# Gated sparse-attention layer with windowed and compressed branches plus quantised FFN

A Trainium2 kernel in raw Bass, and a series of changes to it. Each change is traced through the code, then its result is given.

Each engine runs its own instruction stream, and hand-placed semaphores are all that order the streams. A prologue normalises the input, projects the first head pair, builds the gates in `sig` and runs the FFN; then 16 head pairs follow, 14 of them in a seven-trip `Fori` of two `pair` bodies. Projection, gate, FFN and some transpose results pass through two PSUM banks, `ring[0]` and `ring[1]`: the tensor engine fills a bank and raises `filled[b]`, the scalar or vector engine evacuates it and raises `emptied[b]`, and `ring_wait_free` holds the next fill back until `emptied[b]` reaches its ordinal minus one. Each pair with `prep` also projects the next pair into the other slot of `kz`, `q_T` and `v_tok`. The scalar engine computes the exponentials, the vector engine the scores and row scales, and the pool engine the probability scaling, weight splits and constants.

## The inputs

The reference program's inputs, by name, type and shape:

~~~text
L0_attn_inp: float32 [1, 1024, 256]
L0_attn_rms_w: float32 [256]
L0_attn_w_qkv: float32 [256, 6144]
L0_attn_k_pos: float32 [32, 64, 64]
L0_attn_v_pos: float32 [32, 64, 64]
L0_attn_kc_w: float32 [32, 64, 64, 64]
L0_attn_kc_b: float32 [32, 64]
L0_attn_vc_w: float32 [32, 64, 64, 64]
L0_attn_vc_b: float32 [32, 64]
L0_attn_mem_kv: float32 [2, 32, 4, 64]
L0_attn_w_comb: float32 [256, 96]
L0_attn_b_comb: float32 [96]
L0_attn_w_out: float32 [2048, 256]
L0_ffn_w1: float32 [1024, 256]
L0_ffn_b1: float32 [1024]
L0_ffn_w2: float32 [256, 1024]
L0_ffn_b2: float32 [256]
~~~

## The kernel

This version passes the check below. Parts that the changes do not touch are left out, as marked.

~~~python
from contextlib import ExitStack
import concourse.bass as bass
from concourse import mybir
F32 = mybir.dt.float32
F32R = mybir.dt.float32r
ALU = mybir.AluOpType
ACT = mybir.ActivationFunctionType
AX = mybir.AxisListType
P = 128
S, DIM, H, DH = 1024, 256, 32, 64
W = 128
CBS = 64
NB = S // CBS
T = S // P
KT = DIM // P
NP = H // 2
DFF = 1024
FT = DFF // P
SCALE = DH ** -0.5
NEG = -1e30
LN_EPS, RMS_EPS, Q_EPS = 1e-5, 1.1920929e-07, 1e-8
ROUND = 1.5 * 2 ** 23
PRO_ITEMS = ([f"{n}{j}" for n in ("xr", "pos") for j in range(4)] + ["k0", "k1", "v0", "v1"]
             + [f"xn{j}" for j in range(4)] + ["q0", "q1", "t0", "t1", "g0", "g1"]
             + [f"{n}{j}" for n in ("w1", "w2") for j in range(4)])
FFN_ITEMS = [f"h{g}_{f}" for g in range(2) for f in range(FT)]
FFN_OUT = [f"f{g}_{j}" for g in range(2) for j in range(2)]
ORDER = PRO_ITEMS + [x for g in range(2) for x in FFN_ITEMS[g * FT:(g + 1) * FT] + FFN_OUT[g * 2:g * 2 + 2]]
RING0 = len(ORDER)
PAIR_ITEMS = ["k0", "k1", "v0", "v1", "q0", "q1", "c0", "c1", "t0", "t1"]
RING_PER_PAIR = len(PAIR_ITEMS)
assert RING0 % 2 == 0 and all(int(x[-1]) % 2 == n % 2 for n, x in enumerate(ORDER))
def layer(nc, inp, rms_w, w_qkv, k_pos, v_pos, kc_w, kc_b, vc_w, vc_b, w_comb, b_comb, w_out,
          w1, b1, w2, b2, out):
    with ExitStack() as ctx:
        def sb(name, shape, dtype=F32, at=ctx):
            return at.enter_context(nc.sbuf_tensor(name, shape, dtype))
        def sem(name):
            return ctx.enter_context(nc.semaphore(name))
# ... lines 40 to 59 left out
        kz.append([kqv1[:, 0], kqv1[:, 1]])
        q_T = [sb("q_T0", [P, S]), kqv1[:, 2]]
        v_T = sb("v_T", [P, S])
        v_tok = [sb("v_tok0", [P, T, P]), kqv1[:, 3].rearrange("p (t n) -> p t n", t=T)]
        kvb = sb("kvb", [P, CBS, 64])
# ... lines 65 to 87 left out
        c_r = sb("c_r", [P, T * 2])
        c_g = sb("c_g", [P, T * 2])
        pc_T = sb("pc_T", [P, S], F32R)
        conv_s = sb("conv_s", [P, P])
        ck_bd = sb("ck_bd", [P, 2 * NB])
        cv_f = sb("cv_f", [P, P])
        cv_bd = sb("cv_bd", [P, P], F32R)
        ident = sb("ident", [P, P])
        sel = sb("sel", [P, 64])
        sel_v = sb("sel_v", [P, 3, 32])
        ones = sb("ones", [P, P])
        mask_l = sb("mask_l", [P, 2, W])
        mask_c = sb("mask_c", [P, T, NB])
        block_m = sb("block_m", [P, 2, DH])
        rms_c = sb("rms_c", [P, KT])
        b1_c = sb("b1_c", [P, FT])
        b2_r = sb("b2_r", [P, DIM])
        bc_r = sb("bc_r", [P, 3 * H])
        wcomb = sb("wcomb", [P, KT, 3 * H])
        stat = sb("stat", [P, 8, T])
        wstat = sb("wstat", [P, 12])
        sig = sb("sig", [P, T, 3 * H])
        xr = xc = xr_xn
        w1_s = raw[:, 0:2048].rearrange("p (j c) -> p j c", j=FT)
        w2_s = raw[:, 2048:4096].rearrange("p (j f) -> p j f", j=2)
        pos_raw = raw[:, 4096:6144].rearrange("p (h d) -> p h d", h=H)
        w_abs = s_neg[:].rearrange("p a b c -> p (a b c)")
        g_f = s_neg[:].rearrange("p a b c -> p (a b c)").rearrange("p (a n) -> p a n", a=2)
        bn = sb("bn", [P, T, 6])
        mv = sb("mv", [P, T, 2])
        bank = [ctx.enter_context(nc.psum_tensor(f"bank{n}", [P, 512], F32)) for n in range(8)]
        ring, p_conv, p_sim, p_pt, p_o, p_y = bank[0:2], bank[2], bank[3:5], bank[5], bank[6], bank[7]
        ck_ps = p_conv[:, 128:160]
        cv_ps = p_conv[0:96, 192:256]
        csim_ps = p_conv[:, 256:512].rearrange("p (b h n) -> p b h n", b=T, h=2)
        x_in = [sem(f"x_in{g}") for g in range(4)]
        rms_in, small_in, w12_in, pos_in = sem("rms_in"), sem("small_in"), sem("w12_in"), sem("pos_in")
        proj_in = [sem(f"proj_in{s}") for s in range(2)]
        conv_in = [sem(f"conv_in{s}") for s in range(2)]
        bias_in = [sem(f"bias_in{s}") for s in range(2)]
        outw_in = [sem(f"outw_in{s}") for s in range(2)]
        consts = sem("consts")
        xr_ready, xn_ready = sem("xr_ready"), sem("xn_ready")
        rt_in, rt_out = sem("rt_in"), sem("rt_out")
# ... lines 132 to 134 left out
        wscale, w2q_ready, b2_added = sem("wscale"), sem("w2q_ready"), sem("b2_added")
        glog, gexp, gates = sem("glog"), sem("gexp"), sem("gates")
        filled = [sem(f"ring_filled{n}") for n in range(2)]
        emptied = [sem(f"ring_emptied{n}") for n in range(2)]
        bd2_ready, bd_ready, conv_done, conv_evac = sem("bd2_ready"), sem("bd_ready"), sem("conv_done"), sem("conv_evac")
        sel_done, ckcv, csim_done = sem("sel_done"), sem("ckcv"), sem("csim_done")
        csim_read, cs_ready, ce_ready, pc_ready = sem("csim_read"), sem("cs_ready"), sem("ce_ready"), sem("pc_ready")
# ... lines 142 to 150 left out
        FREE_SIM, FREE_EXP, FREE_PT, FREE_PV, FREE_Y, FREE_BANK = 2, 4, 4, 2, 3, 1
        def wait_filled(eng, k):
            eng.wait_ge(filled[k % 2], k // 2 + 1)
        def pro(name):
            return ORDER.index(name)
        class Pair:
            def __init__(self, i, s):
                self.i, self.s, self.p = i, s, i * 2 + s
                self.nxt = None if s == -1 else (1 - s)
                self.nxt_use = i + s
            def ordinal_last(self, name):
                return self.p * (RING_PER_PAIR // 2) + (RING0 // 2 + 1)
            def ordinal(self, name):
                return self.p * (RING_PER_PAIR // 2) + (RING0 // 2 + PAIR_ITEMS.index(name) // 2 + 1)
        def ring_wait_free(pe, b, ordinal):
            pe.wait_ge(emptied[b], ordinal - 1)
        block = ctx.enter_context(nc.Block())
        @block.sync
        def _(sp):
            def load_proj(q, s):
                for kt in range(KT):
                    sp.dma_start(proj_w[s][:, kt], w_qkv[kt * P:(kt + 1) * P].rearrange("c (j n) -> c j n", j=3)[:, :, bass.ds(q * P, P)]).then_inc(proj_in[s], 16)
            def load_conv(q, s):
                for kv, src in enumerate((kc_w, vc_w)):
                    for h in range(2):
                        sp.dma_start(conv_w[s][64 * h:64 * h + 64, kv],
                                     src[bass.ds(q * 2 + h, 1)].rearrange("a o i t -> (a i) o t")).then_inc(conv_in[s], 16)
            def load_bias(q, s):
                for kv, src in enumerate((kc_b, vc_b)):
                    for h in range(2):
                        r = 32 * kv + 16 * h
                        sp.dma_start(conv_b[s][r:r + 16, 64 * kv:64 * kv + 64],
                                     src[bass.ds(q * 2 + h, 1)].broadcast_to([16, DH])).then_inc(bias_in[s], 16)
            def load_outw(q, s):
                sp.dma_start(out_w[s][:], w_out[bass.ds(q * P, P)]).then_inc(outw_in[s], 16)
# ... lines 186 to 197 left out
            load_conv(0, 0)
            sp.wait_ge(consts, 1)
            load_bias(0, 0)
            load_outw(0, 0)
            load_proj(1, 1)
            load_bias(1, 1)
            load_outw(1, 1)
            sp.wait_ge(filled[1], pro("f1_1") // 2 + 1)
            load_conv(1, 1)
            def pair(i, s):
                p = i * 2 + s
                sp.wait_ge(filled[1], p * (RING_PER_PAIR // 2) + (RING0 // 2 - 2))
                load_proj(p + 2, s)
                sp.wait_ge(conv_evac, p + 1)
                load_conv(p + 2, s)
                load_bias(p + 2, s)
                sp.wait_ge(y_done, p * 4 + (FREE_Y + 4))
                load_outw(p + 2, s)
            with sp.Fori(0, NP // 2 - 1) as i:
                pair(i, 0)
                pair(i, 1)
            for m in range(4):
                sp.wait_ge(y_added, 4 * (NP - 1) + m + 1 + FREE_BANK)
                sp.dma_start(out[0, 256 * m:256 * m + 256].rearrange("(b p) c -> p b c", p=P),
                             acc[:, 2 * m:2 * m + 2]).then_inc(stored, 16)
            sp.wait_ge(stored, 64)
        @block.gpsimd
        def _(pool):
            n = [0]
            def link(ins):
                n[0] += 1
                ins.then_inc(pch, 1)
                pool.wait_ge(pch, n[0])
            for s in range(2):
                link(pool.memset(conv_b[s][:], 0.0))
            pool.sem_inc(consts, 1)
            link(pool.memset(ident[:], 0.0))
            link(pool.affine_select(out=ident[:], in_=ident[:], compare_op=ALU.not_equal, fill=1.0, base=0,
                                    pattern=[[-1, P]], channel_multiplier=1))
            pool.sem_inc(consts, 1)
            link(pool.memset(ones[:], 1.0))
            def split_weights(slot, use, q):
                split_high(slot, use, 0)
                split_high(slot, use, 1)
                split_low(slot, q, 0)
                split_low(slot, q, 1)
            def split_high(slot, use, kt):
                if kt == 0:
                    pool.wait_ge(proj_in[slot], (use + 1) * 32)
                    pool.sem_inc(split_begun, 1)
                pool.tensor_copy(out=pw_h[:, kt], in_=proj_w[slot][:, kt]).then_inc(w_split, 1)
            def split_low(slot, q, kt):
                pool.wait_ge(w_split, q * 4 + (kt + 2))
                pool.tensor_tensor(out=pw_l[:, kt], in0=proj_w[slot][:, kt], in1=pw_h[:, kt], op=ALU.subtract).then_inc(w_split, 1)
                if kt == KT - 1:
                    pool.wait_ge(w_split, q * 4 + 4)
            split_weights(0, 0, 0)
            link(pool.memset(kz[0][0][64:128], 0.0))
            link(pool.memset(kz[0][1][0:64], 0.0))
            link(pool.memset(kvb[:], 0.0))
            pool.sem_inc(consts, 1)
            link(pool.memset(mask_l[:], 0.0))
            link(pool.memset(mask_c[:], 0.0))
# ... lines 261 to 269 left out
            for part in range(3):
                for sign in (1, -1):
                    link(pool.affine_select(out=block_m[32 * part:32 * part + 32], in_=block_m[32 * part:32 * part + 32],
                                            compare_op=ALU.is_ge, fill=0.0, base=15 if sign < 0 else 0,
                                            pattern=[[-16 * sign, 2], [0, DH]], channel_multiplier=sign))
            link(pool.memset(ck_bd[:], 0.0))
            link(pool.memset(cv_f[:], 0.0))
            link(pool.tensor_copy(out=cv_bd[:], in_=cv_f[:]))
            pool.tensor_copy(out=pc_T[:].rearrange("p (b n) -> p b n", b=T), in_=cv_f[:].unsqueeze(1).broadcast_to([P, T, P])).then_inc(consts, 1)
            pool.sem_inc(sim_read, FREE_SIM)
            pool.sem_inc(exp_done, FREE_EXP)
# ... lines 281 to 285 left out
            def build(q, slot, kv):
                for h in range(2):
                    r = slice(64 * h, 64 * h + 64)
                    src = (kz[slot][h] if kv == 0 else v_T)[r, 0:512].rearrange("p (n t) -> p t n", t=CBS)
                    pos = pos_T[r, bass.ds(q, 1), kv].rearrange("p a t -> p (a t)").unsqueeze(2).broadcast_to([64, CBS, NB // 2])
                    c = 32 * kv + 16 * h
                    pool.tensor_tensor(out=kvb[r, :, c:c + NB // 2], in0=src, in1=pos, op=ALU.add).then_inc(bd_ready, 1)
                    pool.wait_ge(bd_ready, q * 4 + (2 * kv + h + 1))
# ... lines 294 to 307 left out
            build(0, 0, 1)
            pool.wait_ge(filled[1], pro("q1") // 2 + 1)
            split_weights(1, 0, 1)
            for b in range(2):
                pool.wait_ge(filled[b], pro(f"h1_{FT - 2 + b}") // 2 + 1)
            link(pool.memset(kz[1][0][64:128], 0.0))
            link(pool.memset(kz[1][1][0:64], 0.0))
            pool.sem_inc(consts, 1)
            def pair(i, s, prep, split):
                pr = Pair(i, s)
                def scale(b):
                    lo = 0 if b else W
                    pool.wait_ge(r_ready, pr.p * T + (b + 1))
                    pool.tensor_tensor(out=prob[:, b % 4, :, lo:], in0=prob[:, b % 4, :, lo:],
                                       in1=rloc[:, b].unsqueeze(2).broadcast_to([P, 2, 2 * W - lo]), op=ALU.mult).then_inc(p_ready, 1)
                scale(0)
                if prep:
                    pool.wait_ge(conv_done, pr.p + 1)
                    pool.wait_ge(emptied[0], pr.ordinal("k0"))
                    build(pr.p + 1, pr.nxt, 0)
                    pool.wait_ge(emptied[0], pr.ordinal("v0"))
                    build(pr.p + 1, pr.nxt, 1)
                for b in range(1, T):
                    scale(b)
                    if split and b == 2:
                        pool.wait_ge(filled[1], pr.ordinal("q1"))
                    if split and b in (2, 3):
                        split_high(s, i + 1, b - 2)
                    if split and b in (4, 5):
                        split_low(s, pr.p + 2, b - 4)
# ... lines 338 to 343 left out
        def _(pe):
            cnt = [0]
            def item_pro(name, fn):
                k = pro(name)
                if k >= 2:
                    pe.wait_ge(emptied[k % 2], k // 2)
                fn(ring[k % 2]).then_inc(filled[k % 2], 1)
            def tr4(blocks, idn=None):
                def f(ps):
                    for j, a in enumerate(blocks):
                        w = a.shape[0]
                        last = pe.transpose(ps[:, j * w:(j + 1) * w], a, ident[0:w, 0:w])
                    return last
                return f
            def project(j, half):
                def f(ps):
                    parts = [(w, x, kt) for kt in range(KT) for w, x in ((pw_h, xr_h), (pw_l, xr_h), (pw_h, xr_l))]
                    for n, (w, x, kt) in enumerate(parts):
                        last = pe.matmul(ps[:], w[:, kt, j, :], x[:, kt, half * 512:half * 512 + 512],
                                         start=(n == 0), stop=(n == len(parts) - 1))
                    return last
                return f
            def v_back(half):
                return tr4([v_T[:, (4 * half + j) * P:(4 * half + j + 1) * P] for j in range(4)])
            def conv(slot, t0, t1):
                for t in range(t0, t1):
                    g = 64 * (t % 2)
                    last = pe.matmul(p_conv[g:g + 64, 0:128], kvb[:, t, :],
                                     conv_w[slot][:, :, :, t].rearrange("p a o -> p (a o)"),
                                     start=(t < 2), stop=(t >= CBS - 2), skip_group_check=True)
                return last
            pe.wait_ge(consts, 2)
            for kt in range(KT):
                for half in range(2):
# ... lines 378 to 401 left out
                def f(ps, g=g):
                    for j in range(4):
                        for kt in range(KT):
                            last = pe.matmul(ps[:, j * 96:(j + 1) * 96], xr_T[:, kt, (4 * g + j) * P:(4 * g + j + 1) * P],
                                             wcomb[:, kt], start=(kt == 0), stop=(kt == KT - 1))
                    return last
# ... lines 408 to 419 left out
                    def f(ps, g=g, ft=ft):
                        for kt in range(KT):
                            for x in (xn_h, xn_l):
                                last = pe.matmul(ps[:], w1_T[:, kt, ft * P:(ft + 1) * P], x[:, kt, g * 512:g * 512 + 512],
                                                 start=(kt == 0 and x is xn_h), stop=(kt == KT - 1 and x is xn_l))
                        return last
                    item_pro(f"h{g}_{ft}", f)
                for j in range(2):
                    def f(ps, g=g, j=j):
                        for m in range(2):
                            for ft in range(FT):
                                if j == m == 0:
                                    pe.wait_ge(g_split, FT * g + ft + 1)
                                for x in (g_h, g_l):
                                    last = pe.matmul(ps[:, m * DIM:(m + 1) * DIM], x[:, ft, (2 * j + m) * P:(2 * j + m + 1) * P],
                                                     w2_T[:, ft], start=(ft == 0 and x is g_h), stop=(ft == FT - 1 and x is g_l))
                        return last
                    item_pro(f"f{g}_{j}", f)
            pe.wait_ge(bd_ready, 4)
            pe.wait_ge(bd2_ready, 4)
            pe.wait_ge(conv_in[0], 64)
            conv(0, 0, CBS).then_inc(conv_done, 1)
            def pair(i, s, prep):
                pr = Pair(i, s)
                p, nx = pr.p, pr.nxt
                def item(name, fn):
                    b = int(name[1])
                    ring_wait_free(pe, b, pr.ordinal(name) if prep else pr.ordinal_last(name))
                    fn(ring[b]).then_inc(filled[b], 1)
                def sim(b):
                    if b == 1:
                        pe.wait_ge(y_added, p * 4 + FREE_BANK)
                    pe.wait_ge(sim_read, p * T + (b + 1))
                    lo = (b - 1) * W if b else 0
                    for h in range(2):
                        last = pe.matmul(p_sim[b % 2][:, h * 256 + (0 if b else W):(h + 1) * 256], q_T[s][:, b * P:(b + 1) * P],
                                         kz[s][h][:, lo:(b + 1) * W], start=True, stop=True)
                    last.then_inc(sim_done, 1)
                def turn_probs(b):
                    pe.wait_ge(p_ready, p * T + (b + 1))
                    pe.wait_ge(pt_evac, p * T + (b + FREE_BANK))
                    for h in range(2):
                        for c in range(0 if b else 1, 2):
                            last = pe.transpose(p_pt[:, (2 * h + c) * P:(2 * h + c + 1) * P],
                                                prob[:, b % 4, h, c * W:(c + 1) * W], ident[:])
                    last.then_inc(pt_done, 1)
                def pv(b):
                    pe.wait_ge(pt_evac, p * T + (b + 1 + FREE_BANK))
                    for c in range(0 if b else 1, 2):
                        for h in range(2):
                            last = pe.matmul(p_o[64 * h:64 * h + 64, (b % 4) * P:(b % 4 + 1) * P],
                                             v_tok[s][:, b - 1 + c, 64 * h:64 * h + 64], prob_T[:, b % 2, 2 * h + c, :],
                                             start=False, stop=True, skip_group_check=True)
                    last.then_inc(pv_done, 1)
                def comp_out(half):
                    pe.wait_ge(emptied[half], pr.ordinal(f"c{half}") if prep else pr.ordinal_last(f"c{half}"))
                    pe.wait_ge(o_evac, p * 2 + (half + FREE_BANK))
                    pe.matmul(p_o[:], cv_bd[:], pc_T[:, half * 512:half * 512 + 512], start=True, stop=False,
                              skip_group_check=True)
                def y(j):
# ... lines 480 to 489 left out
                    for m in range(2):
                        c = (2 * (j % 2) + m) * P
                        last = pe.matmul(bank_y[:, m * DIM:(m + 1) * DIM], o_T[:, half, c:c + P], out_w[s][:], start=True, stop=True)
                    last.then_inc(y_done, 1)
                pe.wait_ge(conv_evac, p + 1)
                for h in range(2):
# ... lines 496 to 505 left out
                for b in range(T):
                    last = pe.matmul(csim_ps[:, b].rearrange("p h n -> p (h n)"), q_T[s][:, b * P:(b + 1) * P], ck_bd[:],
                                     start=True, stop=True, skip_group_check=True)
                last.then_inc(csim_done, 1)
                if prep:
                    item("v0", project(2, 0))
# ... lines 512 to 520 left out
                    def f(ps, half=half):
                        for j in range(4):
                            last = pe.transpose(ps[0:96, j * P:(j + 1) * P],
                                                c_p[:, 4 * half + j].rearrange("p a n -> p (a n)").bitcast(F32), ident[:])
                        return last
                    item(f"c{half}", f)
                comp_out(0)
                for b in range(T):
                    if b:
                        turn_probs(b)
                        if b + 2 < T:
                            sim(b + 2)
                    if prep:
                        if b == 0:
                            for half in range(2):
                                pe.wait_ge(emptied[half], pr.ordinal(f"v{half}"))
                                item(f"t{half}", v_back(half))
                        else:
                            if b == 1:
                                pe.wait_ge(bd_ready, p * 4 + 8)
                                pe.wait_ge(bd2_ready, p * 4 + 8)
                                pe.wait_ge(conv_in[nx], (pr.nxt_use + 1) * 64)
                                pe.wait_ge(csim_read, p + 1)
                            conv(nx, 8 * (b - 1), 8 * b)
# ... lines 545 to 547 left out
                    if b in (5, 6):
                        y(b - 5)
                if prep:
                    conv(nx, 56, CBS).then_inc(conv_done, 1)
                y(2)
                y(3)
            pe.wait_ge(consts, 5)
            with pe.Fori(0, NP // 2 - 1) as i:
                pair(i, 0, True)
                pair(i, 1, True)
            pair(NP // 2 - 1, 0, True)
            pair(NP // 2 - 1, 1, False)
        @block.scalar
        def _(act):
            def item_pro(name):
                k = pro(name)
                assert k % 2 == 0
                act.wait_ge(filled[0], k // 2 + 1)
                return ring[0]
            def take(name, slot, ps, ins_wait=None):
                if name == "k0":
                    act.copy(kz[slot][0][0:64, 0:512], ps[0:64, :])
                    return act.copy(kz[slot][1][64:128, 0:512], ps[64:128, :])
                if name == "v0":
                    return act.copy(v_T[:, 0:512], ps[:])
                if name == "q0":
                    return act.mul(q_T[slot][:, 0:512], ps[:], SCALE)
                if name == "t0":
                    return act.copy(v_tok[slot][:, 0:4].rearrange("p b n -> p (b n)"), ps[:])
                return act.copy(pc_T[0:96, 0:512], ps[0:96, :])
            for r in range(2):
                act.wait_ge(rt_in, r + 1)
                act.activation(stat[:, 4 + r], stat[:, 2 + r], ACT.Sqrt).then_inc(rt_out, 1)
            act.wait_ge(rms_in, 16)
            for kt in range(KT):
                ps = item_pro(f"xr{2 * kt}")
                act.activation(xr_T[:, kt, 0:512], ps[:], ACT.Copy, scale=rms_c[:, kt:kt + 1]).then_inc(xr_T_ready, 1)
                act.activation(xr_h[:, kt, 0:512], ps[:], ACT.Copy, scale=rms_c[:, kt:kt + 1]).then_inc(emptied[0], 1)
            for m in range(4):
                wait_filled(act, pro(f"pos{m}"))
                act.copy(pos_T[:, 4 * m:4 * m + 4].rearrange("p a b c -> p (a b c)"), ring[m % 2][:]).then_inc(emptied[m % 2], 1)
            def abs_sums(n, w_s):
                act.wait_ge(w12_in, 32)
                for half in range(2):
                    part = w_s[:, 4 * half:4 * half + 4] if n == 0 else w_s[:, half:half + 1]
                    if n + half:
                        act.wait_ge(wabs, 2 * n + half)
                    act.activation(w_abs.rearrange("p (a b) -> p a b", a=part.shape[1]), part, ACT.Abs,
                                   accum_out=wstat[:, 4 + 2 * n + half:5 + 2 * n + half]).then_inc(wabs, 1)
            act.wait_ge(consts, 3)
            abs_sums(0, w1_s)
            take("k0", 0, item_pro("k0")).then_inc(emptied[0], 1)
            abs_sums(1, w2_s)
            take("v0", 0, item_pro("v0")).then_inc(emptied[0], 1)
            for kt in range(KT):
                for half in range(2):
                    wait_filled(act, pro(f"xn{2 * kt + half}"))
                    act.copy(xn_h[:, kt, 512 * half:512 * half + 512], ring[half][:]).then_inc(xn_h_ready, 1)
            for name in ("q0", "t0"):
                take(name, 0, item_pro(name)).then_inc(emptied[0], 1)
            ps = item_pro("g0")
            act.copy(sig[:, 0:4].rearrange("p b n -> p (b n)"), ps[:, 0:384]).then_inc(emptied[0], 1)
            for kt in range(KT):
                act.activation(w1_T[:, kt, 0:512], item_pro(f"w1{2 * kt}")[:], ACT.Copy, bias=-ROUND).then_inc(emptied[0], 1)
            for m in (0, 2):
                act.activation(w2_T[:, 2 * m:2 * m + 2].rearrange("p f e -> p (f e)"), item_pro(f"w2{m}")[:],
                               ACT.Copy, bias=-ROUND).then_inc(emptied[0], 1)
            act.wait_ge(glog, 1)
            act.activation(sig[:], sig[:], ACT.Exp, scale=-1.0).then_inc(gexp, 1)
            act.wait_ge(small_in, 64)
            for g in range(2):
                for ft in range(FT):
                    k = pro(f"h{g}_{ft}")
                    n = FT * g + ft
                    wait_filled(act, k)
                    if n >= 2:
                        act.wait_ge(g_split, n - 1)
                    if ft % 2 == 0:
                        act.activation(g_h[:, ft], ring[k % 2][:], ACT.Gelu, bias=b1_c[:, ft:ft + 1]).then_inc(gh_ready, 1)
                    act.activation(g_f[:, ft % 2], ring[k % 2][:], ACT.Gelu, bias=b1_c[:, ft:ft + 1]).then_inc(emptied[k % 2], 1)
            def pair(i, s, prep):
                pr = Pair(i, s)
                p = pr.p
                def evac(name):
                    act.wait_ge(filled[0], pr.ordinal(name) if prep else pr.ordinal_last(name))
                    take(name, s if name == "c0" else pr.nxt, ring[0]).then_inc(emptied[0], 1)
                def exps(b):
                    lo = 0 if b else W
                    act.wait_ge(sim_read, p * T + (b + 1 + FREE_SIM))
                    act.wait_ge(pt_done, p * T + (b + 1))
                    for h in range(2):
                        act.activation(prob[:, b % 4, h, lo:], s_neg[:, b % 2, h, lo:], ACT.Exp, bias=ncol[:, b, h:h + 1],
                                       scale=-1.0, accum_out=lsum[:, b, h:h + 1]).then_inc(exp_done, 1)
                exps(0)
                if prep:
                    evac("k0")
                act.wait_ge(cs_ready, p + 1)
                act.activation(c_e[:], c_s[:], ACT.Exp).then_inc(ce_ready, 1)
                if prep:
                    evac("v0")
                exps(1)
                if prep:
                    evac("q0")
                evac("c0")
                for b in range(T):
                    act.wait_ge(pt_done, p * T + (b + 1 + FREE_PT))
                    act.wait_ge(pv_done, p * T + (b - 1 + FREE_PV))
                    turned = p_pt[:].rearrange("p (a n) -> p a n", a=4)
                    which = slice(0, 4) if b else slice(1, 4, 2)
                    act.copy(prob_T[:, b % 2, which], turned[:, which]).then_inc(pt_evac, 1)
                    if b + 2 < T:
                        exps(b + 2)
                    if b == 0 and prep:
                        evac("t0")
            act.wait_ge(consts, 5)
            with act.Fori(0, NP // 2 - 1) as i:
                pair(i, 0, True)
                pair(i, 1, True)
            pair(NP // 2 - 1, 0, True)
            pair(NP // 2 - 1, 1, False)
        @block.vector
        def _(dve):
            n = [0]
            def link(ins):
                n[0] += 1
                ins.then_inc(dch, 1)
                dve.wait_ge(dch, n[0])
            def item_pro(name):
                k = pro(name)
                dve.wait_ge(filled[k % 2], k // 2 + 1)
                return ring[k % 2]
            def over(a):
                return a.unsqueeze(2).broadcast_to([P, T, DIM])
            for b in range(T):
                if b % 2 == 0:
                    dve.wait_ge(x_in[b // 2], 16)
                last = dve.bn_stats(out=bn[:, b], in_=acc[:, b])
            link(last)
            for b in range(T):
                last = dve.bn_aggr(out=mv[:, b], in_=bn[:, b])
            link(last)
            var = mv[:, :, 1]
            dve.tensor_scalar(stat[:, 2], var, LN_EPS, None, ALU.add).then_inc(rt_in, 1)
# ... lines 691 to 700 left out
            def evac_pro(name, dst, kt=None):
                ps = item_pro(name)
                if kt is None:
                    dve.tensor_copy(dst, ps[:]).then_inc(emptied[1], 1)
                else:
                    dve.tensor_scalar(dst, ps[:], rms_c[:, kt:kt + 1], None, ALU.mult).then_inc(emptied[1], 1)
            def take(name, slot, ps):
                if name == "k1":
                    dve.tensor_copy(kz[slot][0][0:64, 512:1024], ps[0:64, :])
                    return dve.tensor_copy(kz[slot][1][64:128, 512:1024], ps[64:128, :])
                if name == "v1":
                    return dve.tensor_copy(v_T[:, 512:1024], ps[:])
                if name == "q1":
                    return dve.tensor_scalar(q_T[slot][:, 512:1024], ps[:], SCALE, None, ALU.mult)
                if name == "t1":
                    return dve.tensor_copy(v_tok[slot][:, 4:8].rearrange("p b n -> p (b n)"), ps[:])
                return dve.tensor_copy(pc_T[0:96, 512:1024], ps[0:96, :])
            def build(q, kv, ps):
                for h in range(2):
                    r = slice(64 * h, 64 * h + 64)
                    pos = pos_T[r, bass.ds(q, 1), kv].rearrange("p a t -> p (a t)").unsqueeze(2).broadcast_to([64, CBS, NB // 2])
                    c = 32 * kv + 16 * h + NB // 2
                    dve.tensor_tensor(out=kvb[r, :, c:c + NB // 2], in0=ps[r, :].rearrange("p (n t) -> p t n", t=CBS),
                                      in1=pos, op=ALU.add).then_inc(bd2_ready, 1)
            dve.wait_ge(rms_in, 16)
            for kt in range(KT):
# ... lines 727 to 736 left out
            for b in range(T):
                dve.tensor_scalar(xc[:, b], acc[:, b], mv[:, b, 0:1], stat[:, 6, b:b + 1], ALU.subtract, ALU.mult).then_inc(xn_ready, 1)
            dve.wait_ge(consts, 3)
            for half in range(2):
                dve.wait_ge(emptied[half], pro(f"pos{2 + half}") // 2 + 1)
            def prep0(name):
                ps = item_pro(name)
                if name in ("k1", "v1"):
                    build(0, int(name == "v1"), ps)
                take(name, 0, ps).then_inc(emptied[1], 1)
# ... lines 747 to 767 left out
            ps = item_pro("g1")
            dve.tensor_copy(sig[:, 4:8].rearrange("p b n -> p (b n)"), ps[:, 0:384]).then_inc(emptied[1], 1)
            for b in range(2):
                dve.wait_ge(emptied[b], pro(f"g{b}") // 2 + 1)
            dve.tensor_tensor(out=sig[:], in0=sig[:], in1=bc_r[:].unsqueeze(1).broadcast_to([P, T, 3 * H]), op=ALU.add).then_inc(glog, 1)
            for kt in range(KT):
                ps = item_pro(f"w1{2 * kt + 1}")
# ... lines 775 to 792 left out
            def conv_out(q, slot, use):
                dve.wait_ge(conv_done, q + 1)
                dve.wait_ge(bias_in[slot], (use + 1) * 64)
                dve.tensor_tensor(out=conv_s[:], in0=p_conv[:, 0:128], in1=conv_b[slot][:], op=ALU.add).then_inc(conv_evac, 1)
            dve.wait_ge(gexp, 1)
            link(dve.tensor_scalar(sig[:], sig[:], 1.0, None, ALU.add))
            link(dve.reciprocal(sig[:], sig[:]))
# ... lines 800 to 804 left out
            CCHAIN, LCHAIN = 9, 8
            def pair(i, s, prep):
# ... lines 807 to 809 left out
                def link_c(ins):
                    c[0] += 1
                    ins.then_inc(cchain, 1)
                    dve.wait_ge(cchain, p * CCHAIN + c[0])
                def evac(name):
                    dve.wait_ge(filled[1], pr.ordinal(name) if prep else pr.ordinal_last(name))
                    if name in ("k1", "v1"):
                        build(p + 1, int(name == "v1"), ring[1])
                    take(name, s if name == "c1" else pr.nxt, ring[1]).then_inc(emptied[1], 1)
                def scores(b):
                    c0 = 0 if b else 1
                    dve.wait_ge(sim_done, p * T + (b + 1))
                    dve.wait_ge(exp_done, (p * T + b) * 2 + 2)
                    dve.sem_inc(step_begun, 1)
                    for h in range(2):
                        ins = dve.tensor_tensor_reduce(
                            out=s_neg[:, b % 2, h, c0 * W:].rearrange("p (c j) -> p c j", j=W),
                            in0=p_sim[b % 2][:, h * 256 + c0 * W:(h + 1) * 256].rearrange("p (c j) -> p c j", j=W),
                            in1=mask_l[:, c0:], scale=-1.0, scalar=-NEG * 2, op0=ALU.add, op1=ALU.min,
                            accum_out=ncol[:, b, h:h + 1])
                    ins.then_inc(sim_read, 1)
                def row_scale(b):
                    l[0] += 1
                    dve.wait_ge(exp_done, (p * T + b) * 2 + (2 + FREE_EXP))
                    dve.reciprocal(rinv[:, b], lsum[:, b]).then_inc(lchain, 1)
                    dve.wait_ge(lchain, p * LCHAIN + l[0])
                    dve.tensor_tensor(out=rloc[:, b], in0=rinv[:, b], in1=gate_p[:, 0, b], op=ALU.mult).then_inc(r_ready, 1)
                def y_add(j):
                    dve.wait_ge(y_done, p * 4 + (j + 1 + FREE_Y))
                    dve.wait_ge(y_added, p * 4 + (j + FREE_BANK))
                    a = acc[:, 2 * j:2 * j + 2].rearrange("p b c -> p (b c)")
                    dve.tensor_tensor(out=a, in0=a, in1=(p_y if j < 3 else p_sim[1])[:], op=ALU.add).then_inc(y_added, 1)
                def o_out(half):
                    dve.wait_ge(pv_done, p * T + (4 * half + 4 + FREE_PV))
                    dve.wait_ge(y_done, p * 4 + (2 * half - 2 + FREE_Y))
                    dve.tensor_copy(o_T[:, half], p_o[:]).then_inc(o_evac, 1)
# ... lines 846 to 853 left out
                scores(0)
                if prep:
                    evac("k1")
                row_scale(0)
                dve.wait_ge(csim_done, p + 1)
                dve.tensor_tensor(out=c_s[:], in0=csim_ps, in1=mask_c[:].unsqueeze(2).broadcast_to([P, T, 2, NB]), op=ALU.add).then_inc(csim_read, 1)
                dve.wait_ge(csim_read, p + 1)
                cs2 = c_s[:].rearrange("p b h n -> p (b h) n")
                link_c(dve.tensor_reduce(c_m[:], cs2, AX.X, ALU.max))
                dve.tensor_tensor(out=cs2, in0=cs2, in1=c_m[:].unsqueeze(2).broadcast_to([P, 2 * T, NB]), op=ALU.subtract).then_inc(cs_ready, 1)
                if prep:
                    evac("v1")
                scores(1)
                dve.wait_ge(ce_ready, p + 1)
                ce2 = c_e[:].rearrange("p b h n -> p (b h) n")
                link_c(dve.tensor_reduce(c_l[:], ce2, AX.X, ALU.add))
                link_c(dve.reciprocal(c_r[:], c_l[:]))
                link_c(dve.tensor_tensor(out=c_g[:], in0=c_r[:], in1=gate_p[:, 1].rearrange("p b h -> p (b h)"), op=ALU.mult))
                link_c(dve.tensor_tensor(out=c_f[:].rearrange("p b (h n) -> p (b h) n", h=2), in0=ce2,
                                         in1=c_g[:].unsqueeze(2).broadcast_to([P, 2 * T, NB]), op=ALU.mult))
                link_c(dve.tensor_copy(c_p[:, :, 0:3:2], c_f[:].unsqueeze(2).broadcast_to([P, T, 2, 2 * NB])))
                dve.tensor_tensor(out=c_p[:, :, 1], in0=c_f[:], in1=c_p[:, :, 0], op=ALU.subtract).then_inc(pc_ready, 1)
                row_scale(1)
                if prep:
                    evac("q1")
                evac("c1")
                for b in range(T):
                    if b == 4:
                        o_out(0)
                    if b + 2 < T:
                        scores(b + 2)
                        row_scale(b + 2)
                    if b == 0 and prep:
                        evac("t1")
                    if b in (6, 7):
                        y_add(b - 6)
                o_out(1)
                if prep:
                    conv_out(p + 1, pr.nxt, pr.nxt_use)
                y_add(2)
                y_add(3)
                assert c[0] == CCHAIN and l[0] == LCHAIN, (c, l)
            dve.wait_ge(consts, 5)
            with dve.Fori(0, NP // 2 - 1) as i:
                pair(i, 0, True)
                pair(i, 1, True)
            pair(NP // 2 - 1, 0, True)
            pair(NP // 2 - 1, 1, False)
_INS = ["L0_attn_inp", "L0_attn_rms_w", "L0_attn_w_qkv", "L0_attn_k_pos", "L0_attn_v_pos", "L0_attn_kc_w",
        "L0_attn_kc_b", "L0_attn_vc_w", "L0_attn_vc_b", "L0_attn_w_comb", "L0_attn_b_comb", "L0_attn_w_out",
        "L0_ffn_w1", "L0_ffn_b1", "L0_ffn_w2", "L0_ffn_b2"]
def kernel(**inputs):
# ... lines 906 to 911 left out
    for name in _INS:
        a = _np.ascontiguousarray(inputs[name])
        arrays[f"in_{name}_dram"] = a
        args.append(nc.dram_tensor(f"in_{name}_dram", a.shape, _mybir.dt.from_np(a.dtype), kind="ExternalInput").ap())
    args.append(nc.dram_tensor("out_0_dram", (1, S, DIM), F32, kind="ExternalOutput").ap())
# ... lines 917 to 920 left out
~~~

## The check

Each version is built for the chip and then run in the instruction-level simulator with its race detector on. The run must end, and the outputs must be finite and agree with the reference within bounds. A version can fail by a data race (a PSUM bank conflict among them), a semaphore race, a deadlock, NaN or inf, wrong values, a read of memory that it has not written, or a refusal by the build. The simulator fills memory that was never written with NaN and refuses most reads of bytes that still belong to an earlier tile.

## Change 1, to the kernel above

~~~diff
--- before.py
+++ after.py
@@ -106,6 +106,7 @@
         wcomb = sb("wcomb", [P, KT, 3 * H])
         stat = sb("stat", [P, 8, T])
         wstat = sb("wstat", [P, 12])
+        unused = sb("unused", [P, 1])
         sig = sb("sig", [P, T, 3 * H])
         xr = xc = xr_xn
         w1_s = raw[:, 0:2048].rearrange("p (j c) -> p j c", j=FT)
@@ -228,6 +229,7 @@
                 n[0] += 1
                 ins.then_inc(pch, 1)
                 pool.wait_ge(pch, n[0])
+            link(pool.memset(unused[:], 0.0))
             for s in range(2):
                 link(pool.memset(conv_b[s][:], 0.0))
             pool.sem_inc(consts, 1)
@@ -575,6 +577,9 @@
                 if name == "t0":
                     return act.copy(v_tok[slot][:, 0:4].rearrange("p b n -> p (b n)"), ps[:])
                 return act.copy(pc_T[0:96, 0:512], ps[0:96, :])
+            def load_table(func):
+                act.activation(unused[:], unused[:], func)
+            act.wait_ge(consts, 1)
             for r in range(2):
                 act.wait_ge(rt_in, r + 1)
                 act.activation(stat[:, 4 + r], stat[:, 2 + r], ACT.Sqrt).then_inc(rt_out, 1)
@@ -607,13 +612,12 @@
                 take(name, 0, item_pro(name)).then_inc(emptied[0], 1)
             ps = item_pro("g0")
             act.copy(sig[:, 0:4].rearrange("p b n -> p (b n)"), ps[:, 0:384]).then_inc(emptied[0], 1)
+            load_table(ACT.Gelu)
             for kt in range(KT):
                 act.activation(w1_T[:, kt, 0:512], item_pro(f"w1{2 * kt}")[:], ACT.Copy, bias=-ROUND).then_inc(emptied[0], 1)
             for m in (0, 2):
                 act.activation(w2_T[:, 2 * m:2 * m + 2].rearrange("p f e -> p (f e)"), item_pro(f"w2{m}")[:],
                                ACT.Copy, bias=-ROUND).then_inc(emptied[0], 1)
-            act.wait_ge(glog, 1)
-            act.activation(sig[:], sig[:], ACT.Exp, scale=-1.0).then_inc(gexp, 1)
             act.wait_ge(small_in, 64)
             for g in range(2):
                 for ft in range(FT):
@@ -625,6 +629,8 @@
                     if ft % 2 == 0:
                         act.activation(g_h[:, ft], ring[k % 2][:], ACT.Gelu, bias=b1_c[:, ft:ft + 1]).then_inc(gh_ready, 1)
                     act.activation(g_f[:, ft % 2], ring[k % 2][:], ACT.Gelu, bias=b1_c[:, ft:ft + 1]).then_inc(emptied[k % 2], 1)
+            act.wait_ge(glog, 1)
+            act.activation(sig[:], sig[:], ACT.Exp, scale=-1.0).then_inc(gexp, 1)
             def pair(i, s, prep):
                 pr = Pair(i, s)
                 p = pr.p
@@ -645,9 +651,12 @@
                 act.activation(c_e[:], c_s[:], ACT.Exp).then_inc(ce_ready, 1)
                 if prep:
                     evac("v0")
+                if prep:
+                    evac("q0")
                 exps(1)
                 if prep:
-                    evac("q0")
+                    act.wait_ge(filled[1], pr.ordinal("q1"))
+                    act.mul(q_T[pr.nxt][:, 512:1024], ring[1][:], SCALE).then_inc(emptied[1], 1)
                 evac("c0")
                 for b in range(T):
                     act.wait_ge(pt_done, p * T + (b + 1 + FREE_PT))
@@ -661,6 +670,7 @@
                         evac("t0")
             act.wait_ge(consts, 5)
             with act.Fori(0, NP // 2 - 1) as i:
+                load_table(ACT.Exp)
                 pair(i, 0, True)
                 pair(i, 1, True)
             pair(NP // 2 - 1, 0, True)
@@ -874,8 +884,6 @@
                 link_c(dve.tensor_copy(c_p[:, :, 0:3:2], c_f[:].unsqueeze(2).broadcast_to([P, T, 2, 2 * NB])))
                 dve.tensor_tensor(out=c_p[:, :, 1], in0=c_f[:], in1=c_p[:, :, 0], op=ALU.subtract).then_inc(pc_ready, 1)
                 row_scale(1)
-                if prep:
-                    evac("q1")
                 evac("c1")
                 for b in range(T):
                     if b == 4:
~~~

The change adds a one-column `unused` buffer for `load_table` calls, moves the `Exp` of `sig` after the FFN activations, and moves the pair loop's `q1` evacuation from the vector to the scalar engine. Two things are to be checked: whether each `load_table` read of `unused` is ordered after the previous call's write, and whether every `q1` fill of `ring[1]` is released once on `emptied[1]`.

`link(pool.memset(unused[:], 0.0))` comes before the two `conv_b` memsets and `pool.sem_inc(consts, 1)`, and `act.wait_ge(consts, 1)` stands ahead of every call. There is one `load_table(ACT.Gelu)` and then one `load_table(ACT.Exp)` per trip of `act.Fori(0, NP // 2 - 1)`, seven trips. All calls sit on the scalar engine's strict FIFO queue (the Trainium skill, "PSUM — Partial Sum Buffer"), with two whole `pair` bodies between two `Exp` calls.

The waits between two calls order the later call after the earlier one, so each call reads what the previous call wrote, and the values compound. Gelu of 0 leaves 0. The trips then write 1, 2.718, 15.15 and about 3.8e6. The fifth trip takes exp of 3.8e6, far above the 88.7 where float32 overflows, and writes infinity to all 128 rows of `unused`.

For `q1`, the vector engine's `evac("q1")` goes and one `act.mul` with `.then_inc(emptied[1], 1)` replaces it under `if prep`, so each fill is released once. The diff itself creates `unused` and only `load_table` reads it, so a chip's output would be unharmed; the check still counts the infinities.

Verdict: it produces NaN or inf.

Result: the version produced NaN or inf.

~~~text
NonfiniteError: dt.float32@unused_set:[[1, 128], [1, 1]]_acted has 128 nonfinite elements, 100%
~~~

## Change 2, to the kernel above

~~~diff
--- before.py
+++ after.py
@@ -645,9 +645,12 @@
                 act.activation(c_e[:], c_s[:], ACT.Exp).then_inc(ce_ready, 1)
                 if prep:
                     evac("v0")
+                if prep:
+                    evac("q0")
                 exps(1)
                 if prep:
-                    evac("q0")
+                    act.wait_ge(filled[1], pr.ordinal("q1"))
+                    act.mul(q_T[pr.nxt][:, 512:1024], ring[1][:], SCALE).then_inc(emptied[1], 1)
                 evac("c0")
                 for b in range(T):
                     act.wait_ge(pt_done, p * T + (b + 1 + FREE_PT))
~~~

The change moves the scalar engine's `q0` evacuation ahead of `exps(1)` and adds a scalar `q1` evacuation that writes `q_T[pr.nxt]` and increments `emptied[1]`. Two things are to be checked: whether each `q1` fill of `ring[1]` raises `emptied[1]` exactly once, and whether the second half of `q_T[pr.nxt]` has only writes that are ordered before its readers.

`RING0` is 50, so in pair 0 `ordinal("q1")` is 28 and `ordinal("c1")` is 29. The vector engine still runs `evac("q1")`, which waits for `filled[1]` at 28, reads `ring[1]` and raises `emptied[1]`. The new `act.mul` waits for the same 28, reads the same bank and raises `emptied[1]` too. One fill gets two releases. After `k1` and `v1` the count is 27, and `ring_wait_free` for `c1` asks for 28, which either engine supplies alone.

The vector engine reaches `evac("q1")` only after `row_scale(1)`, which waits for `exps(1)`; the `act.mul` stands directly behind `exps(1)`. The vector engine's last write of `c_p`, with `pc_ready`, stands ahead of `row_scale(1)`. So the scalar release lets the tensor engine transpose `c_p` into bank 1 while the vector engine has yet to read `q1` there, and its wait for 28 does not cover those writes.

The second half of `q_T[pr.nxt]` also has two unordered writers. The bank is met first, because the vector instruction reads `ring[1]` before it writes `q_T`.

Verdict: it fails with a data race.

Result: the version failed with a data race.

~~~text
PsumBankConflict: PSUM bank conflict (core 0): DVE READ(bank1) and the earlier PE WRITE(bank1) both use PSUM bank 1, partitions 0-31, and nothing orders them: the earlier instruction is PE instruction #460 and engine DVE is only synchronized with PE instructions through #448. Two engines may not access one 2048-byte PSUM bank within the same 32-partition quadrant at the same time, reads included and whether or not their bytes overlap (here partitions 0-95 on PE and 0-127 on DVE): the bank is one single-ported RAM per partition and the hardware does not arbitrate. On trn2 the NEFF runs to completion and NRT reports TRAINIUM_NC_ERROR_TYPE_PSUM_COLLISION (NRT_EXEC_COMPLETED_WITH_ERR, code 1004), a colliding read can return corrupted data and a colliding Activation or DVE write is mostly dropped; measured for every pairing of a PE write, an Activation read or write and a DVE read or write in one block, clean across quadrants and across banks. Order the two with a semaphore wait, or put them on different banks. (neuron-cc's scheduler fences such pairs, in a pass concourse does not run; Tile serializes the accesses to each PSUM bank.)
[cut]
~~~

## Change 3, to the kernel above

This one passes the check and is taken as given; later changes start from it.

~~~diff
--- before.py
+++ after.py
@@ -106,6 +106,7 @@
         wcomb = sb("wcomb", [P, KT, 3 * H])
         stat = sb("stat", [P, 8, T])
         wstat = sb("wstat", [P, 12])
+        unused = sb("unused", [P, 2])
         sig = sb("sig", [P, T, 3 * H])
         xr = xc = xr_xn
         w1_s = raw[:, 0:2048].rearrange("p (j c) -> p j c", j=FT)
@@ -228,6 +229,7 @@
                 n[0] += 1
                 ins.then_inc(pch, 1)
                 pool.wait_ge(pch, n[0])
+            link(pool.memset(unused[:], 0.0))
             for s in range(2):
                 link(pool.memset(conv_b[s][:], 0.0))
             pool.sem_inc(consts, 1)
@@ -575,6 +577,9 @@
                 if name == "t0":
                     return act.copy(v_tok[slot][:, 0:4].rearrange("p b n -> p (b n)"), ps[:])
                 return act.copy(pc_T[0:96, 0:512], ps[0:96, :])
+            def load_table(func):
+                act.activation(unused[:, 0:1], unused[:, 1:2], func)
+            act.wait_ge(consts, 1)
             for r in range(2):
                 act.wait_ge(rt_in, r + 1)
                 act.activation(stat[:, 4 + r], stat[:, 2 + r], ACT.Sqrt).then_inc(rt_out, 1)
@@ -607,13 +612,12 @@
                 take(name, 0, item_pro(name)).then_inc(emptied[0], 1)
             ps = item_pro("g0")
             act.copy(sig[:, 0:4].rearrange("p b n -> p (b n)"), ps[:, 0:384]).then_inc(emptied[0], 1)
+            load_table(ACT.Gelu)
             for kt in range(KT):
                 act.activation(w1_T[:, kt, 0:512], item_pro(f"w1{2 * kt}")[:], ACT.Copy, bias=-ROUND).then_inc(emptied[0], 1)
             for m in (0, 2):
                 act.activation(w2_T[:, 2 * m:2 * m + 2].rearrange("p f e -> p (f e)"), item_pro(f"w2{m}")[:],
                                ACT.Copy, bias=-ROUND).then_inc(emptied[0], 1)
-            act.wait_ge(glog, 1)
-            act.activation(sig[:], sig[:], ACT.Exp, scale=-1.0).then_inc(gexp, 1)
             act.wait_ge(small_in, 64)
             for g in range(2):
                 for ft in range(FT):
@@ -625,6 +629,8 @@
                     if ft % 2 == 0:
                         act.activation(g_h[:, ft], ring[k % 2][:], ACT.Gelu, bias=b1_c[:, ft:ft + 1]).then_inc(gh_ready, 1)
                     act.activation(g_f[:, ft % 2], ring[k % 2][:], ACT.Gelu, bias=b1_c[:, ft:ft + 1]).then_inc(emptied[k % 2], 1)
+            act.wait_ge(glog, 1)
+            act.activation(sig[:], sig[:], ACT.Exp, scale=-1.0).then_inc(gexp, 1)
             def pair(i, s, prep):
                 pr = Pair(i, s)
                 p = pr.p
@@ -645,9 +651,12 @@
                 act.activation(c_e[:], c_s[:], ACT.Exp).then_inc(ce_ready, 1)
                 if prep:
                     evac("v0")
+                if prep:
+                    evac("q0")
                 exps(1)
                 if prep:
-                    evac("q0")
+                    act.wait_ge(filled[1], pr.ordinal("q1"))
+                    act.mul(q_T[pr.nxt][:, 512:1024], ring[1][:], SCALE).then_inc(emptied[1], 1)
                 evac("c0")
                 for b in range(T):
                     act.wait_ge(pt_done, p * T + (b + 1 + FREE_PT))
@@ -661,6 +670,7 @@
                         evac("t0")
             act.wait_ge(consts, 5)
             with act.Fori(0, NP // 2 - 1) as i:
+                load_table(ACT.Exp)
                 pair(i, 0, True)
                 pair(i, 1, True)
             pair(NP // 2 - 1, 0, True)
@@ -874,8 +884,6 @@
                 link_c(dve.tensor_copy(c_p[:, :, 0:3:2], c_f[:].unsqueeze(2).broadcast_to([P, T, 2, 2 * NB])))
                 dve.tensor_tensor(out=c_p[:, :, 1], in0=c_f[:], in1=c_p[:, :, 0], op=ALU.subtract).then_inc(pc_ready, 1)
                 row_scale(1)
-                if prep:
-                    evac("q1")
                 evac("c1")
                 for b in range(T):
                     if b == 4:
~~~

## Change 4, on top of change 3

~~~diff
--- before.py
+++ after.py
@@ -578,7 +578,7 @@
                     return act.copy(v_tok[slot][:, 0:4].rearrange("p b n -> p (b n)"), ps[:])
                 return act.copy(pc_T[0:96, 0:512], ps[0:96, :])
             def load_table(func):
-                act.activation(unused[:, 0:1], unused[:, 1:2], func)
+                act.activation(unused[:], unused[:], func)
             act.wait_ge(consts, 1)
             for r in range(2):
                 act.wait_ge(rt_in, r + 1)
~~~

The change makes `load_table` read and write the whole of `unused` in place, where it had read the second column and written the first. Two things are to be checked: whether the wait on `consts` orders the pool engine's memset of `unused` before the first call, and whether each later call's read of `unused` is ordered after the previous call's write.

`link(pool.memset(unused[:], 0.0))` waits for its own `pch` count, the `conv_b` memsets follow, and then `pool.sem_inc(consts, 1)`. `act.wait_ge(consts, 1)` stands ahead of the first call, `load_table(ACT.Gelu)`. So that call reads zeros in both columns, and Gelu of 0 writes zeros back.

The later calls are `load_table(ACT.Exp)` at the head of each trip of `act.Fori(0, NP // 2 - 1)`, seven in all. They run from the one scalar queue, a strict FIFO by the Trainium skill ("PSUM — Partial Sum Buffer"), with two full `pair` bodies between them. The waits between two calls order each after the previous one, so each reads the previous call's result, now that input and output are the same bytes. The sequence is 1, 2.718, 15.15, about 3.8e6, and then exp of 3.8e6. Float32 exp overflows beyond 88.7, so the fifth trip writes infinity to 128 rows of two columns.

In the version it starts from, `unused` serves `load_table` alone, so a chip's output would be unaffected. The check fails a version for infinities, and `unused` holds 256 of them.

Verdict: it produces NaN or inf.

Result: the version produced NaN or inf.

~~~text
NonfiniteError: dt.float32@unused_set:[[2, 128], [1, 2]]_acted has 256 nonfinite elements, 100%
~~~
